# Deferring the bias and router-weight loads, and rebalancing Vector and GpSimd work in the attention prologue and first iteration

A Trainium2 kernel in raw Bass, reviewed for correctness before it was run.

## The reference

~~~python
import numpy as np
import jax
import jax.numpy as jnp
def _softmax(x, axis=-1):
    return jax.nn.softmax(x, axis=axis)
def _gelu(x):
    return jax.nn.gelu(x, approximate=True)
def _silu(x):
    return jax.nn.silu(x)
def _sigmoid(x):
    return jax.nn.sigmoid(x)
def _layernorm(x, axis=-1, eps=1e-05):
    m = jnp.mean(x, axis=axis, keepdims=True)
    v = jnp.var(x, axis=axis, keepdims=True)
    return (x - m) / jnp.sqrt(v + eps)
def _scatter_add(tgt, idx, src, axis=0):
    return tgt.at[idx].add(src)
def _segment_sum(src, seg, n):
    return jax.ops.segment_sum(src, seg, n)
kernel_name = 'mk_xattn_ffn_d1_seqx_r2_e5b600'
def setup_inputs(seed: int=0):
    np.random.seed(seed)
    _w = jnp.asarray
    def _rec_inputs():
        import jax
        import jax.numpy as jnp
        _rk = jax.random.key(seed)
        x = 7.22e-05 + 1 * jax.random.normal(jax.random.fold_in(_rk, 1), (16, 224, 512), jnp.float32)
        _lenS = 224 - jax.random.randint(jax.random.fold_in(_rk, 7), (16,), 0, max(1, 224 // 4) + 1, jnp.int32)
        _lenS2 = 750 - jax.random.randint(jax.random.fold_in(_rk, 8), (16,), 0, max(1, 750 // 4) + 1, jnp.int32)
        _ctx_768P = jax.random.normal(jax.random.fold_in(_rk, 11), (16, 16, 384), jnp.float32)
        _ctx_768c = jax.random.dirichlet(jax.random.fold_in(_rk, 511), 0.3 * jnp.ones((16,), jnp.float32), (16, 750))
        _ctx_768t = jnp.einsum('bsk,bkd->bsd', _ctx_768c, _ctx_768P)
        _ctx_768t = _ctx_768t * jax.lax.rsqrt(jnp.mean(jnp.square(_ctx_768t)) + 1e-12) * 0.953939
        ctx_768 = -0.000191848 + 0.999787 * (_ctx_768t + 0.3 * jax.random.normal(jax.random.fold_in(_rk, 611), (16, 750, 384), jnp.float32))
        _validS = jnp.arange(224)[None, :] < _lenS[:, None]
        _validS2 = jnp.arange(750)[None, :] < _lenS2[:, None]
        _causal = jnp.tril(jnp.ones((224, 224), dtype=bool))
        mask_BxS2_bk0 = jnp.logical_not(jnp.broadcast_to(_validS2[:, :], (16, 750)))
        return (x, ctx_768, mask_BxS2_bk0)
    x, ctx_768, mask_BxS2_bk0 = _rec_inputs()
    def _L0_xattn_setup():
        import jax, jax.numpy as jnp
        import numpy as np
        HEADS = 8
        DIM_HEAD = 64
        QUERY_DIM = 512
        CONTEXT_DIM = 384
        INNER = HEADS * DIM_HEAD
        key = jax.random.key(seed)
        ks = jax.random.split(key, 8)
        b, n, j = (4, 1024, 1024)
        x = jax.random.normal(ks[0], (b, n, QUERY_DIM), dtype=jnp.float32)
        context = jax.random.normal(ks[1], (b, j, CONTEXT_DIM), dtype=jnp.float32)
        mask = jax.random.randint(ks[2], (b, j), 0, 2).astype(jnp.bool_)
        W_q = jax.random.normal(ks[3], (QUERY_DIM, INNER), dtype=jnp.float32) / np.sqrt(QUERY_DIM)
        W_k = jax.random.normal(ks[4], (CONTEXT_DIM, INNER), dtype=jnp.float32) / np.sqrt(CONTEXT_DIM)
        W_v = jax.random.normal(ks[5], (CONTEXT_DIM, INNER), dtype=jnp.float32) / np.sqrt(CONTEXT_DIM)
        W_o = jax.random.normal(ks[6], (INNER, QUERY_DIM), dtype=jnp.float32) / np.sqrt(INNER)
        b_o = jax.random.normal(ks[7], (QUERY_DIM,), dtype=jnp.float32) * 0.01
        return {'x': x, 'context': context, 'mask': mask, 'W_q': W_q, 'W_k': W_k, 'W_v': W_v, 'W_o': W_o, 'b_o': b_o}
    _L0_xattn_all = _L0_xattn_setup()
    _L0_xattn_in = {k: v for k, v in _L0_xattn_all.items() if k in ('W_q', 'W_k', 'W_v', 'W_o', 'b_o')}
    del _L0_xattn_all
    def _L0_ffn_setup():
        import jax, jax.numpy as jnp
        import numpy as np
        import math
        EMBED_DIM = 512
        FFN_DIM = 2048
        N_EXPERTS = 8
        TOP_K = 2
        CAP_FACTOR = 1.25
        key = jax.random.key(seed)
        k0, k1, k2, k3 = jax.random.split(key, 4)
        B, S = (4, 1024)
        x = jax.random.normal(k0, (B, S, EMBED_DIM), dtype=jnp.float32)
        Wr = jax.random.normal(k1, (EMBED_DIM, N_EXPERTS), dtype=jnp.float32) * 0.02
        W1 = jax.random.normal(k2, (N_EXPERTS, EMBED_DIM, FFN_DIM), dtype=jnp.float32) * 0.02
        W2 = jax.random.normal(k3, (N_EXPERTS, FFN_DIM, EMBED_DIM), dtype=jnp.float32) * 0.02
        return {'x': x, 'Wr': Wr, 'W1': W1, 'W2': W2}
    _L0_ffn_all = _L0_ffn_setup()
    _L0_ffn_in = {k: v for k, v in _L0_ffn_all.items() if k in ('Wr', 'W1', 'W2')}
    del _L0_ffn_all
    return {'x': x, 'ctx_768': ctx_768, 'mask_BxS2_bk0': mask_BxS2_bk0, 'L0_xattn_W_q': _L0_xattn_in['W_q'], 'L0_xattn_W_k': _L0_xattn_in['W_k'], 'L0_xattn_W_v': _L0_xattn_in['W_v'], 'L0_xattn_W_o': _L0_xattn_in['W_o'], 'L0_xattn_b_o': _L0_xattn_in['b_o'], 'L0_ffn_Wr': _L0_ffn_in['Wr'], 'L0_ffn_W1': _L0_ffn_in['W1'], 'L0_ffn_W2': _L0_ffn_in['W2']}
def reference(x, ctx_768, mask_BxS2_bk0, L0_xattn_W_q, L0_xattn_W_k, L0_xattn_W_v, L0_xattn_W_o, L0_xattn_b_o, L0_ffn_Wr, L0_ffn_W1, L0_ffn_W2):
    import jax
    import jax.numpy as jnp
    def _L0_xattn_ref(x, context, mask, W_q, W_k, W_v, W_o, b_o):
        import jax, jax.numpy as jnp
        import numpy as np
        HEADS = 8
        DIM_HEAD = 64
        QUERY_DIM = 512
        CONTEXT_DIM = 384
        INNER = HEADS * DIM_HEAD
        b, n, _ = x.shape
        j = context.shape[1]
        scale = DIM_HEAD ** (-0.5)
        q = (x @ W_q).reshape(b, n, HEADS, DIM_HEAD)
        k = (context @ W_k).reshape(b, j, HEADS, DIM_HEAD)
        v = (context @ W_v).reshape(b, j, HEADS, DIM_HEAD)
        sim = jnp.einsum('bihd,bjhd->bhij', q, k) * scale
        max_neg = -jnp.finfo(sim.dtype).max
        sim = jnp.where(mask[:, None, None, :], sim, max_neg)
        attn = jax.nn.softmax(sim, axis=-1)
        out = jnp.einsum('bhij,bjhd->bihd', attn, v).reshape(b, n, INNER)
        return out @ W_o + b_o
    def _L0_ffn_ref(x, Wr, W1, W2):
        import jax, jax.numpy as jnp
        import numpy as np
        import math
        EMBED_DIM = 512
        FFN_DIM = 2048
        N_EXPERTS = 8
        TOP_K = 2
        CAP_FACTOR = 1.25
        B, S, D = x.shape
        t = B * S
        xf = x.reshape(t, D)
        probs = jax.nn.softmax(xf.astype(jnp.float32) @ Wr, axis=-1)
        topk_probs, topk_experts = jax.lax.top_k(probs, TOP_K)
        cap = max(math.ceil(t * TOP_K * CAP_FACTOR / N_EXPERTS), 1)
        y = jnp.zeros_like(xf)
        for e in range(N_EXPERTS):
            mask = topk_experts == e
            gate = jnp.sum(jnp.where(mask, topk_probs, 0.0), axis=-1)
            has = jnp.any(mask, axis=-1)
            g_masked = jnp.where(has, gate, -jnp.inf)
            vals, idx = jax.lax.top_k(g_masked, cap)
            g = jnp.where(jnp.isfinite(vals), vals, 0.0)
            xe = xf[idx]
            h = jax.nn.relu(xe @ W1[e]) @ W2[e]
            y = y.at[idx].add(g[:, None] * h)
        return y.reshape(B, S, D)
    x = x + _L0_xattn_ref(_layernorm(x, axis=-1), ctx_768, mask_BxS2_bk0, L0_xattn_W_q, L0_xattn_W_k, L0_xattn_W_v, L0_xattn_W_o, L0_xattn_b_o)
    x = x + _L0_ffn_ref(_layernorm(x, axis=-1), L0_ffn_Wr, L0_ffn_W1, L0_ffn_W2)
    return x
_drawn_inputs = setup_inputs
def setup_inputs(seed=0):
    import zlib
    import numpy as np
    out = dict(_drawn_inputs(seed))
    spreads = {}
    factors = {'L0_xattn_b_o': 5.494}
    for name, (base, spread) in spreads.items():
        noise = np.random.default_rng([zlib.crc32(name.encode()), seed]).standard_normal(out[name].shape)
        drawn = base * np.exp(spread * noise) if base else spread * noise
        out[name] = jnp.asarray(drawn.astype(out[name].dtype))
    for name, factor in factors.items():
        out[name] = (out[name] * factor).astype(out[name].dtype)
    return out
~~~

## The kernel before

This version passed the check below.

Parts that the change does not touch are left out, as marked.

~~~python
from contextlib import ExitStack
import concourse.bass as bass
from concourse import mybir
F32 = mybir.dt.float32
F32R = mybir.dt.float32r
I32 = mybir.dt.int32
U32 = mybir.dt.uint32
U8 = mybir.dt.uint8
ALU = mybir.AluOpType
ACT = mybir.ActivationFunctionType
AX = mybir.AxisListType
B, S, D = 16, 224, 512
SK, DC = 750, 384
H, DH = 8, 64
E, F = 8, 2048
NTOK = B * S
CAP = 1120
R = 112
NT = NTOK // R
KC = 125
NKEY = 2 * KC
DCH, CCH = D // 128, DC // 128
HP = H // 2
EPS = 1e-5
BIG = 3.4028234663852886e38
SCALE = -(DH ** -0.5)
NPAIR = B // 2
TP = 4
CAPT = (CAP + 127) // 128
BLK = 3
NBLK = CAPT // BLK
FCH = F // 128
ZCOLS = 128
NDUMP = CAPT * 128
def f32(ap):
    return ap.bitcast(F32)
def wait_unless_first(engine, sem, value):
    if not isinstance(value, int) or value > 0:
        engine.wait_ge(sem, value)
def held(engine, passed, sem, value):
    engine.wait_ge(sem, value)
    engine.sem_inc(passed, 1)
def preamble(nc, T, A):
    with ExitStack() as ctx:
        mrow = ctx.enter_context(nc.sbuf_tensor("mask_rows", [B, SK], U8))
        m01 = ctx.enter_context(nc.sbuf_tensor("mask_any", [B, 4], F32))
        flag_ps = ctx.enter_context(nc.psum_tensor("flag_ps", [128, 512], F32))
        sem = lambda n: ctx.enter_context(nc.semaphore(n))
        b_in, mask_in, cleared, ident_done = sem("b_in"), sem("mask_in"), sem("cleared"), sem("ident_done")
        flag_step, flag_sum, filled = sem("flag_step"), sem("flag_sum"), sem("filled")
        block = ctx.enter_context(nc.Block())
        @block.sync
        def _(sp):
            sp.dma_start(mrow[:], A["mask"]).then_inc(mask_in, 16)
            load_front(sp, T, A, 0)
            sp.dma_start(T["bias"][:], A["bo"].rearrange("(a n) -> a n", a=1).partition_broadcast(R)).then_inc(b_in, 16)
            sp.dma_start(T["wr"][:], A["wr"].rearrange("(c p) n -> p c n", p=128)).then_inc(b_in, 16)
            sp.wait_ge(b_in, 32)
        @block.gpsimd
        def _(pool):
            pool.memset(T["ident"][:], 0.0).then_inc(cleared, 1)
            pool.wait_ge(cleared, 1)
            pool.affine_select(out=T["ident"][:], in_=T["ident"][:], compare_op=ALU.not_equal, fill=1.0, base=0,
                               pattern=[[-1, 128]], channel_multiplier=1).then_inc(ident_done, 1)
            pool.memset(T["mhalf"][:], -0.5).then_inc(ident_done, 1)
            pool.memset(T["eps"][:], EPS).then_inc(ident_done, 1)
            pool.memset(T["minus_one"][:], -1.0).then_inc(ident_done, 1)
        @block.vector
        def _(dve):
            nc.vector.memset(T["zrow"][:], 0.0).then_inc(filled, 1)
            nc.vector.memset(T["ones"][:], 1.0).then_inc(filled, 1)
            dve.wait_ge(mask_in, 16)
            nc.vector.tensor_reduce(m01[:, 0:1], mrow[:, 0:SK - NKEY], AX.X, ALU.max).then_inc(flag_step, 1)
            nc.vector.tensor_reduce(m01[:, 1:2], mrow[:, SK - NKEY:SK], AX.X, ALU.max).then_inc(flag_step, 1)
# ... lines 75 to 84 left out
            pe.wait_ge(filled, 2)
            nc.tensor.matmul(flag_ps[0:1, 0:1], m01[:, 2:3], T["ones"][0:B, 0:1], start=True, stop=True).then_inc(flag_sum, 1)
def load_front(sp, T, A, p):
    x = A["x"].rearrange("(q t r) d -> q r t d", t=TP, r=R)[bass.ds(p, 1)]
    sp.dma_start(T["x_sb"][:], x.rearrange("o r t d -> (o r) t d")).then_inc(T["x_in"], 16)
    for b in range(2):
        c = A["ctx"].rearrange("(q b) (c r) d -> q b r c d", b=2, r=KC)[bass.ds(p, 1)]
        sp.dma_start(T["c_sb"][:, 2 * b:2 * b + 2, :],
                     c[:, b, :, SK // KC - 2:SK // KC, :].rearrange("o r c d -> (o r) c d")).then_inc(T["c_in"], 16)
def clear_dump_rows(sp, T, A):
    for a in range(CAPT):
        sp.dma_start(A["out"][NTOK + a * 128:NTOK + (a + 1) * 128, :].rearrange("r (a n) -> r a n", n=ZCOLS),
                     T["zrow"][:].unsqueeze(1).to_broadcast([128, D // ZCOLS, ZCOLS])).then_inc(T["dump_cleared"], 16)
PARTS = {"wk": (0, CCH), "wq": (CCH, DCH), "wv": (CCH + DCH, CCH), "wo": (2 * CCH + DCH, DCH)}
WCH = 2 * (CCH + DCH)
def chunks_before(name):
    return PARTS[name][0] + PARTS[name][1]
NU = 16
def order(text):
    named = []
    for word in text.split():
# ... lines 106 to 108 left out
PE_STEPS = order("""
    t-3 q1 s0 k1 o-4 t-2 o-3 s1 s2 t-1 v0 s3 q2 o-2 o-1 t0 wo0 wo1 s4 v1 wo2 t1 v2 o0 v3 s5 o1 tt0 t2 t3
    s6 s7 tt1 wo3 o2 t4 k2 o3 q3 t5 s8 k3 o4 t6 s9 s10 fc0 o5 tt2 t7 s11 tt3 fx0 o6 fx1 t8
    s12 lg0 o7 fx2 t9 lt0 s13 o8 fc1 t10 fc2 o9 t11 s14 fx3 s15 k0 q0 o10 o11 t12
""")
ACT_STEPS = order("""
    o-4 t-3 q1 k1 t-2 o-3 s0 v0 t-1 o-2 q2 o-1 s1 t0 s2 v1 s3 o0 v2 t1 v3 o1 t2 s4 s5 t3 s6 o2 t4 k2 o3
    s7 q3 t5 k3 s8 o4 fc0 t6 o5 t7 s9 fx0 fx1 t8 s10 s11 fx2 t9 o6 s12 fc1 fc2 o7 t10 t11 fx3 o8 o9
    s13 k0 o10 s14 q0 o11 t12 s15
""")
DVE_STEPS = order("""
    s0 t-3 o-4 q1 s1 k1 t-2 fs0 fs1 t-1 o-3 v0 o-2 fs2 fs3 q2 o-1 s2 wo0 fa0 wo1 t0 s3 o0 v1
    s4 wo2 fp0 ap0 ap1 t1 v2 s5 v3 tt0 ap2 o1 t2 fp1 tt1 o2 fp2 s6 t3 wo3 t4 s7 k2 fp3 o3
    s8 ap3 o4 q3 t5 k3 s9 fc0 tt2 t6 tt3 s10 fx0 s11 t7 s12 fx1 o5 o6 lg0 t8 lt0 fx2 t9
    s13 fc1 fc2 t10 o7 fx3 s14 o8 s15 t11 o9 k0 mb0 o10 q0 t12 o11
""")
POOL_STEPS = order("""
    u0 fl0 u1 tl0 tl1 u2 u3 tl2 u4 u5 u6 tl3 u7 u8 u9 u10 u11 bi0 bi1 u12 u13 u14 bi2 bi3 u15
""")
PE_FIRST = order("""
    s0 s1 q1 s2 k1 v0 s3 t0 v1 s4 t1 o0 v2 s5 t2 o1 v3 q2 s6 t3 o2 k2 s7 t4 o3 q3 s8 t5 o4 k3
    s9 t6 fc0 o5 s10 t7 fc1 o6 fx0 s11 t8 o7 fc2 fx1 s12 t9 o8 fx2 s13 t10 o9 fx3 s14 t11 o10 k0 s15 t12 q0 o11
""")
ACT_FIRST = order("""
    s0 w7 s1 w8 q1 w9 s2 k1 v0 t0 s3 v1 t1 s4 o0 w10 v2 t2 s5 o1 w11 v3 q2 t3 s6 o2 w12 k2 t4 s7 o3 w13 q3 t5 s8 o4 k3
    t6 s9 fc0 o5 t7 s10 fc1 o6 fx0 t8 s11 o7 fc2 fx1 t9 s12 o8 fx2 t10 s13 o9 fx3 t11 s14 o10 k0 t12 s15 q0 o11
""")
DVE_FIRST = order("""
    s0 w7 s1 w8 q1 w9 s2 k1 v0 s3 t0 v1 s4 t1 o0 w10 v2 fs0 s5 t2 o1 w11 v3 fs1 q2 s6 t3 o2 w12 k2 fs2 fs3 s7 t4 fa0 o3 w13 q3
    s8 t5 o4 k3 s9 t6 fc0 fp0 o5 fp1 s10 t7 fc1 fp2 o6 fp3 fx0 s11 t8 o7 fc2 fx1 s12 t9 o8 fx2 s13 t10 o9 fx3 s14 t11 o10 k0
    s15 t12 mb0 q0 o11
""")
POOL_FIRST = order("u0 u1 u2 u3 u4 u5 u6 u7 fl0 u8 u9 u10 u11 bi0 u12 bi1 u13 bi2 u14 bi3 u15")
PE_END = order("t-3 o-4 t-2 o-3 wo0 t-1 o-2 wo1 o-1 wo2 tt0 wo3 tt1 tt2 tt3 lg0 lt0")
ACT_END = order("t-3 o-4 t-2 o-3 t-1 o-2 o-1")
DVE_END = order("t-3 o-4 t-2 o-3 wo0 t-1 o-2 wo1 o-1 ap0 wo2 ap1 tt0 wo3 ap2 tt1 ap3 tt2 tt3 lg0 lt0")
RINGED = ("q", "k", "v", "fx", "fc", "wo", "tt", "lg")
SPLIT = ("fx", "fc", "v", "q", "k")
OF_NEXT = order("fx0 fx1 fx2 fx3 fc0 fc1 fc2 q0 k0 fs0 fs1 fs2 fs3 fa0 fp0 fp1 fp2 fp3 mb0 fl0")
def steps(prev, nxt, first, middle, end):
    if not prev:
        return first
    if nxt is None:
        return end
    return middle if nxt else [x for x in middle if x not in OF_NEXT]
def pe_steps(prev, nxt):
    return steps(prev, nxt, PE_FIRST, PE_STEPS, PE_END)
# ... lines 156 to 159 left out
def pool_steps(prev, nxt):
    return steps(prev, nxt, POOL_FIRST, POOL_STEPS, [])
PRO_ORDER = order("fc0 fc1 fc2 fx0 fx1 fx2 fx3 k0 q0")
SPLIT_AT = {("fx", 0): "wk", ("k", 0): "wq"}
def ring_order(prev, nxt):
    return [x for x in pe_steps(prev, nxt) if x[0] in RINGED]
NPRO, NITER, NFIRST = len(PRO_ORDER), len(ring_order(True, True)), len(ring_order(False, True))
HITER = sum(k in SPLIT for k, _ in ring_order(True, True))
# ... lines 168 to 174 left out
def attention_short(nc, T, A):
    with ExitStack() as ctx:
        def sb(name, shape, dt=F32):
            return ctx.enter_context(nc.sbuf_tensor(name, shape, dt))
        def psum(name):
            return ctx.enter_context(nc.psum_tensor(name, [128, 512], F32))
        def sem(name):
            return ctx.enter_context(nc.semaphore(name))
# ... lines 183 to 192 left out
        P = sb("probs", [R, 4, 2, NKEY])
# ... lines 194 to 199 left out
        NS = len(ring_slots)
# ... lines 201 to 225 left out
        def bank(p, prev, nxt, kind, i):
            first = 0 if p is None or not isinstance(p, int) else ring_start(p)
            return psJ[(first + index(p, prev, nxt, kind, i)) % 2]
        def hi_count(p, prev, nxt, kind, i):
# ... lines 230 to 240 left out
        def _(sp):
# ... lines 242 to 258 left out
            load_mask(0)
            for name, (at, n) in PARTS.items():
                for c in range(at, at + n):
                    if c >= NS:
                        sp.wait_ge(w_lo, c - NS + 1)
                    sp.dma_start(ring_slots[c % NS], A[name][(c - at) * 128:(c - at + 1) * 128, :]).then_inc(w_in[c % NS], 16)
                if name == "wv":
                    load_ahead(0)
                    load_rows(0)
            clear_dump_rows(sp, T, A)
            with sp.Fori(1, NPAIR - 1) as p:
                load_ahead(p)
                rows_out(p, True, True)
                load_rows(p)
            rows_out(NPAIR - 1, True, False)
            load_rows(NPAIR - 1)
            rows_out(NPAIR, True, None)
        @block.gpsimd
        def _(pool):
            def rstd(n, var_sem, mv, rs, e_sem, out_sem, cols):
                pool.wait_ge(var_sem, n)
                nc.gpsimd.tensor_tensor(rs, mv, T["eps"][0:R, 0:cols], ALU.add).then_inc(e_sem, 1)
                pool.wait_ge(e_sem, n)
                nc.gpsimd.tensor_tensor(rs, rs, T["mhalf"][0:R, 0:cols], ALU.pow).then_inc(out_sem, 1)
            def front_ln(n):
                rstd(n, var1, mv1[:, :, 1], rs1[:, :], eps1, rs1_done, TP)
            def tail_ln(p, t):
                rstd(TP * p - TP + t + 1, var2, mv2[:, t, 1:2], rs2[:, t:t + 1], eps2, rs2_done, 1)
            def iteration(p, prev, nxt):
                for kind, i in pool_steps(prev, nxt):
                    if kind == "u":
                        pool.wait_ge(exped, NU * p + i + 1)
                        nc.gpsimd.tensor_tensor(rsum[:, i % 4, :], ssum[:, i % 4, :], T["minus_one"][0:R, :], ALU.pow).then_inc(recip, 1)
                        pool.wait_ge(recip, NU * p + i + 1)
                        nc.gpsimd.tensor_tensor(P[:, i % 4], P[:, i % 4], rsum[:, i % 4, :].unsqueeze(2).to_broadcast([R, 2, NKEY]),
                                                ALU.mult).then_inc(normed, 1)
                    elif kind == "fl":
                        front_ln(p + 2)
                    elif kind == "tl":
                        tail_ln(p, i)
                    else:
                        if i == 0:
                            pool.wait_ge(xr_in, 16 * p + 16)
                        nc.gpsimd.tensor_tensor(xr[:, i, :], xr[:, i, :], T["bias"][:], ALU.add).then_inc(biased, 1)
            front_ln(1)
            for h in range(2):
                nc.gpsimd.memset(f32(qz[h][1][:]), 0.0).then_inc(zeros, 1)
            iteration(0, False, True)
            with pool.Fori(1, NPAIR - 1) as p:
                iteration(p, True, True)
            iteration(NPAIR - 1, True, False)
            for t in range(TP):
                tail_ln(NPAIR, t)
        @block.scalar
        def _(act):
            def split_hi(p, prev, nxt, kind, i):
                act.wait_ge(proj_mm, ring(p, prev, nxt, kind, i) + 1)
                src = bank(p, prev, nxt, kind, i)
                if kind == "fx":
                    nc.scalar.activation(xT[0][:, i, :], src[:, 0:TP * R], ACT.Copy).then_inc(proj_hi, 1)
                elif kind == "fc":
                    nc.scalar.activation(cT[0][:, i, :], src[:, 0:TP * KC], ACT.Copy).then_inc(proj_hi, 1)
                elif kind == "v":
                    nc.scalar.activation(v_sb[0][:, i, :, 0:64], v_half(src, 0), ACT.Copy)
                    nc.scalar.activation(v_sb[0][:, i, :, 128:192], v_half(src, 1), ACT.Copy).then_inc(proj_hi, 1)
                elif kind == "q":
                    for h in range(2):
# ... lines 326 to 336 left out
            def iteration(p, prev, nxt):
                for kind, i in act_steps(prev, nxt):
                    if kind in SPLIT:
                        split_hi(p, prev, nxt, kind, i)
                    elif kind == "s":
                        act.wait_ge(masked, NU * p + i + 1)
                        for it in range(2):
                            e = nc.scalar.activation(P[:, i % 4, it, :], P[:, i % 4, it, :], ACT.Exp,
                                                     bias=nmax[:, i % 4, it:it + 1], scale=-1.0,
                                                     accum_out=ssum[:, i % 4, it:it + 1])
                        e.then_inc(exped, 1)
# ... lines 348 to 356 left out
            for kind, i in PRO_ORDER:
# ... lines 358 to 361 left out
                if kind == "q":
                    act.wait_ge(zeros, 4)
                split_hi(None, False, True, kind, i)
            iteration(0, False, True)
# ... lines 366 to 370 left out
        def _(dve):
# ... lines 372 to 388 left out
            def front_stats(n, t):
                if t == 0:
                    dve.wait_ge(x_in, 16 * n)
                s = nc.vector.bn_stats(st1[:, t, :], x_sb[:, t, :])
                if t == TP - 1:
                    s.then_inc(st1_done, 1)
            def front_aggr(n):
# ... lines 396 to 398 left out
                s.then_inc(var1, 1)
            def front_apply(n, t):
                if t == 0:
                    dve.wait_ge(rs1_done, n)
                s = nc.vector.tensor_scalar(x_sb[:, t, :], x_sb[:, t, :], mv1[:, t, 0:1], rs1[:, t:t + 1],
                                            ALU.subtract, ALU.mult)
                if t == TP - 1:
                    s.then_inc(xn_done, 1)
            def mask_bias(n):
                dve.wait_ge(m_in, 32 * n)
                nc.vector.tensor_scalar(mb[:], m_sb[:], 1.0, BIG, ALU.subtract, ALU.mult).then_inc(mbias, 1)
# ... lines 410 to 428 left out
            def iteration(p, prev, nxt):
                for kind, i in dve_steps(prev, nxt):
# ... lines 431 to 453 left out
                    elif kind == "fp":
                        front_apply(p + 2, i)
                    elif kind == "mb":
                        held(dve, passed, masked, NU * p + NU)
                        mask_bias(p + 2)
                    elif kind == "wo":
                        tail_stats(p, prev, nxt, i)
# ... lines 461 to 472 left out
                        src = bank(p, prev, nxt, "lg", 0)
                        nc.vector.tensor_copy(
                            T["logits"][:, :, bass.ds(p * TP - TP, TP)].rearrange("p e t -> p t e"),
                            src[0:R, TP * R:TP * R + TP * E].rearrange("p (t e) -> p t e", e=E)).then_inc(proj_done, 1)
                    elif kind == "w":
                        split_weight(i)
            for t in range(TP):
                front_stats(1, t)
            front_aggr(1)
            for t in range(TP):
                front_apply(1, t)
            for k in range(2):
                nc.vector.memset(f32(v_sb[k][:, :, :, 64:128]), 0.0).then_inc(zeros, 1)
            mask_bias(1)
            for kind, i in PRO_ORDER:
                if (kind, i) in SPLIT_AT:
                    at, n = PARTS[SPLIT_AT[kind, i]]
                    for c in range(at, at + n):
                        split_weight(c)
                split_lo(None, False, True, kind, i)
            iteration(0, False, True)
            with dve.Fori(1, NPAIR - 1) as p:
                iteration(p, True, True)
            iteration(NPAIR - 1, True, False)
            iteration(NPAIR, True, None)
        @block.tensor
        def _(pe):
# ... lines 500 to 510 left out
            def proj(p, prev, nxt, kind, i, n):
                at = ring(p, prev, nxt, kind, i)
                out = bank(p, prev, nxt, kind, i)
                if p is not None or at >= 2:
                    pe.wait_ge(proj_done, at - 1)
                if p is None and kind in ("q", "k"):
                    pe.wait_ge(w_lo, chunks_before("w" + kind))
                if kind == "v" and not prev:
                    pe.wait_ge(w_lo, chunks_before("wv"))
                if kind == "fx":
                    pe.wait_ge(xn_done, n)
                    for t in range(TP):
                        mm = nc.tensor.transpose(out[:, t * R:(t + 1) * R], x_sb[:, t, i * 128:(i + 1) * 128], ident[0:R, 0:R])
                elif kind == "fc":
                    pe.wait_ge(c_in, 32 * n)
                    for j in range(TP):
                        mm = nc.tensor.transpose(out[:, j * KC:(j + 1) * KC], c_sb[:, j, i * 128:(i + 1) * 128], ident[0:KC, 0:KC])
# ... lines 528 to 533 left out
                elif kind == "k":
                    if i == 0:
                        pe.wait_ge(proj_done, ring(p, prev, nxt, "fc", CCH - 1) + 1)
                    mm = product(out[:, 0:TP * KC], lambda k, c: wk[k][:, c, i * 128:(i + 1) * 128], lambda k, c: cT[k][:, c, :], CCH)
                elif kind == "wo":
# ... lines 539 to 552 left out
            def iteration(p, prev, nxt):
                for kind, i in pe_steps(prev, nxt):
# ... lines 555 to 570 left out
                    elif kind == "t":
                        pe.wait_ge(normed, NU * p + i + 1)
                        if not early:
                            pe.wait_ge(pt_lo, NU * p + i - 1)
                        for c in range(2):
# ... lines 576 to 579 left out
                    elif kind == "o":
# ... lines 581 to 583 left out
                        if i % 2 == 0 and (prev or i >= 4):
                            pe.wait_ge(o_lo, NU // 2 * p + i // 2 - 1)
                        mm = product(psO[(i // 2) % 2][:, 0:S], lambda k, c: v_sb[k][:, 2 * b + c, hp, h * DH:h * DH + 128],
                                     lambda k, c: pT[k][:, i % 2, c * S:(c + 1) * S], 2, first=h == 0, last=h == 1)
                        if h:
# ... lines 589 to 593 left out
                        held(pe, passed, lg_copied, p)
                        for t in range(TP):
                            mm = nc.tensor.transpose(out[0:R, TP * R + t * E:TP * R + (t + 1) * E], lgT[:, t * R:(t + 1) * R], ident[0:E, 0:E])
                        mm.then_inc(lg_t, 1)
            for kind, i in PRO_ORDER:
                if kind == "q":
                    pe.wait_ge(zeros, 4)
                proj(None, False, True, kind, i, 1)
            iteration(0, False, True)
            with pe.Fori(1, NPAIR - 1) as p:
                iteration(p, True, True)
            iteration(NPAIR - 1, True, False)
            iteration(NPAIR, True, None)
GSTEPS = 5 + 2 * H + 2
def general_order():
    out = [("xT", c, 0) for c in range(DCH)] + [("cT", c, 0) for c in range(CCH)] + [("v", j, 0) for j in range(SK // KC)]
    for h in range(H):
        out += [("q", h, 0), ("k", h, 0)]
        for it in range(2):
# ... lines 613 to 616 left out
def attention_general(nc, T, A):
    with ExitStack() as ctx:
        def sb(name, shape, dt=F32):
            return ctx.enter_context(nc.sbuf_tensor(f"g_{name}", shape, dt))
        def sem(name):
            return ctx.enter_context(nc.semaphore(f"g_{name}"))
        NK, HALF = SK // KC, SK // 2
        ORDER = general_order()
        w = sb("w", [128, WCH, D])
        wq, wk, wv, wo = (w[:, PARTS[name][0]:chunks_before(name), :] for name in ("wq", "wk", "wv", "wo"))
        x_sb, xr, xn2, c_sb = sb("x", [R, 2, D]), sb("xr", [R, 2, D]), sb("xn2", [R, 2, D]), sb("c", [KC, NK, DC])
        m_sb, mb, P = sb("m", [R, SK], U8), sb("mask_bias", [R, SK]), sb("probs", [R, SK])
        xT, cT = sb("xT", [128, DCH, 2 * R]), sb("cT", [128, CCH, SK])
        qT, kT, v_sb = sb("qT", [DH, 2 * R]), sb("kT", [DH, SK]), sb("v", [KC, NK, D])
        pT, o_sb, oT, x2T = sb("pT", [KC, NK, R]), sb("o", [R, 2, D]), sb("oT", [128, DCH, R]), sb("x2T", [128, DCH, R])
        nmin, ssum = sb("nmin", [R, 3]), sb("ssum", [R, 2])
        st, mv, rs = sb("st", [R, 2, 6]), sb("mv", [R, 2, 2]), sb("rs", [R, 2])
        ps = [ctx.enter_context(nc.psum_tensor(f"g_ps{i}", [128, 512], F32)) for i in range(2)]
        w_in, x_in, c_in, m_in, xr_in, out_done, xn2_out = (sem("w_in"), sem("x_in"), sem("c_in"), sem("m_in"), sem("xr_in"),
                                                            sem("out_done"), sem("xn2_out"))
        made, taken, step, masked, exped, normed = sem("made"), sem("taken"), sem("step"), sem("masked"), sem("exped"), sem("normed")
# ... lines 638 to 640 left out
        N = len(ORDER)
        TAKEN = N - 2
        block = ctx.enter_context(nc.Block())
        @block.sync
        def _(sp):
            sp.wait_ge(T["x_in"], 16)
            sp.wait_ge(T["c_in"], 32)
            for name, (at, n) in PARTS.items():
                sp.dma_start(w[:, at:at + n, :], A[name].rearrange("(c p) n -> p c n", p=128)).then_inc(w_in, 16)
            clear_dump_rows(sp, T, A)
            with sp.Fori(0, B) as b:
                rows = lambda ap: ap.rearrange("(q t r) d -> q r t d", t=2, r=R)[bass.ds(b, 1)].rearrange("o r t d -> (o r) t d")
                sp.wait_ge(taken, 1 + TAKEN * b)
                sp.dma_start(x_sb[:], rows(A["x"])).then_inc(x_in, 16)
                sp.dma_start(xr[:], rows(A["x"])).then_inc(xr_in, 16)
                sp.dma_start(c_sb[:], A["ctx"].rearrange("q (c r) d -> q r c d", r=KC)[bass.ds(b, 1)]
                             .rearrange("o r c d -> (o r) c d")).then_inc(c_in, 16)
                sp.dma_start(m_sb[:], A["mask"][bass.ds(b, 1), :].partition_broadcast(R)).then_inc(m_in, 16)
                sp.wait_ge(x2_done, 2 * b + 2)
                sp.dma_start(rows(A["out"][0:NTOK, :]), xr[:]).then_inc(out_done, 16)
# ... lines 661 to 663 left out
                held(sp, passed, xn2_out, 16 * b + 16)
        @block.gpsimd
        def _(pool):
            def rstd(n, cols, v, r):
                pool.wait_ge(var, n)
                nc.gpsimd.tensor_tensor(r, v, T["eps"][0:R, 0:cols], ALU.add).then_inc(eps, 1)
                pool.wait_ge(eps, n)
                nc.gpsimd.tensor_tensor(r, r, T["mhalf"][0:R, 0:cols], ALU.pow).then_inc(rs_done, 1)
            with pool.Fori(0, B) as b:
                rstd(3 * b + 1, 2, mv[:, :, 1], rs[:, :])
                for it in range(2):
                    rstd(3 * b + it + 2, 1, mv[:, it, 1:2], rs[:, it:it + 1])
        @block.scalar
        def _(act):
            with act.Fori(0, B) as b:
                for i in range(2 * H):
                    act.wait_ge(masked, 2 * H * b + i + 1)
                    nc.scalar.activation(P[:], P[:], ACT.Exp, bias=nmin[:, 2:3], scale=-1.0, accum_out=ssum[:, 0:1]).then_inc(exped, 1)
        @block.vector
        def _(dve):
            dve.sem_inc(taken, 1)
            with dve.Fori(0, B) as b:
                done = [0]
                def then(ins):
                    done[0] += 1
                    ins.then_inc(step, 1)
                    held(dve, passed, step, GSTEPS * b + done[0])
                dve.wait_ge(m_in, 16 * b + 16)
                then(nc.vector.tensor_scalar(mb[:], m_sb[:], 1.0, BIG, ALU.subtract, ALU.mult))
                dve.wait_ge(x_in, 16 * b + 16)
                for it in range(2):
                    then(nc.vector.bn_stats(st[:, it, :], x_sb[:, it, :]))
# ... lines 696 to 702 left out
                for it in range(2):
                    then(nc.vector.tensor_tensor(xr[:, it, :], xr[:, it, :], T["bias"][:], ALU.add))
                for n, (kind, i, it) in enumerate(ORDER):
                    if kind == "s":
# ... lines 707 to 714 left out
                    elif kind == "v":
                        last = nc.vector.tensor_copy(v_sb[:, i, :], ps[0][0:KC, :])
                    elif kind == "q":
                        last = nc.vector.tensor_copy(qT[:], ps[0][0:DH, 0:2 * R])
# ... lines 719 to 755 left out
                assert done[0] == GSTEPS
        @block.tensor
        def _(pe):
            ident = T["ident"]
            def product(out, stationary, moving, n):
                for c in range(n):
                    mm = nc.tensor.matmul(out, stationary(c), moving(c), start=c == 0, stop=c == n - 1)
                return mm
            pe.wait_ge(w_in, 64)
            with pe.Fori(0, B) as b:
                for n, (kind, i, it) in enumerate(ORDER):
                    pe.wait_ge(taken, 1 + TAKEN * b + sum(k != "wo" for k, _, _ in ORDER[:n]))
                    if kind == "x2T":
                        pe.wait_ge(xn2_done, 2 * b + it + 1)
                    mine = slice(it * R, (it + 1) * R)
                    if kind == "xT":
                        pe.wait_ge(xn_done, 2 * b + 2)
                        for t in range(2):
                            mm = nc.tensor.transpose(ps[0][:, t * R:(t + 1) * R], x_sb[:, t, i * 128:(i + 1) * 128], ident[0:R, 0:R])
                    elif kind == "cT":
                        pe.wait_ge(c_in, 16 * b + 16)
                        for j in range(NK):
                            at = j % (NK // 2) * KC
# ... lines 779 to 795 left out
                    elif kind == "o":
                        mm = product(ps[0][0:R, 0:DH], lambda c: pT[:, c, :], lambda c: v_sb[:, c, i * DH:(i + 1) * DH], NK)
                    elif kind in ("oT", "x2T"):
                        src = o_sb if kind == "oT" else xn2
# ... lines 800 to 803 left out
                    else:
                        mm = product(ps[0][0:R, 0:E], lambda c: x2T[:, c, :], lambda c: T["wr"][:, c, :], DCH)
                    mm.then_inc(made, 1)
def over_experts(ap):
# ... lines 808 to 814 left out
PIECES = 4
WPAIRS = FCH // 2
EARLY = 2
# ... lines 818 to 870 left out
def router(nc, T, A):
    with ExitStack() as ctx:
        def sb(name, shape, dt=F32):
            return ctx.enter_context(nc.sbuf_tensor(name, shape, dt))
        def sem(name):
            return ctx.enter_context(nc.semaphore(name))
        W = {"rank": sb("rank", [R, E, NT]), "rest": sb("rest", [R, E, NT]), "eq": sb("eq", [R, E, NT]),
# ... lines 878 to 882 left out
        ps = ctx.enter_context(nc.psum_tensor("count_ps", [128, 512], F32))
# ... lines 884 to 891 left out
        @block.gpsimd
        def _(pool):
            nc.gpsimd.iota(rank_i[:], pattern=[[-1, E], [0, NT]], base=E, channel_multiplier=0).then_inc(iotas, 1)
            nc.gpsimd.iota(id_i[:], pattern=[[R, NT]], base=0, channel_multiplier=1).then_inc(iotas, 1)
            nc.gpsimd.iota(iota_i[:], pattern=[[1, 128]], base=0, channel_multiplier=0).then_inc(iotas, 1)
            nc.gpsimd.iota(iota_t[:], pattern=[[128, CAPT + 1]], base=0, channel_multiplier=0).then_inc(iotas, 1)
            nc.gpsimd.iota(dump_i[:], pattern=[[128, CAPT]], base=NTOK, channel_multiplier=1).then_inc(iotas, 1)
            nc.gpsimd.memset(T["ones_m"][:], 1.0).then_inc(consts, 1)
            nc.gpsimd.memset(T["after"][:], 1.0).then_inc(consts, 1)
            nc.gpsimd.memset(T["not_first"][:], 1.0).then_inc(consts, 1)
            pool.wait_ge(consts, 3)
            nc.gpsimd.affine_select(out=T["after"][:], in_=T["after"][:], compare_op=ALU.is_gt, fill=0.0, base=0,
                                    pattern=[[1, R]], channel_multiplier=-1).then_inc(consts, 1)
            nc.gpsimd.memset(T["not_first"][:, :, 0:1], 0.0).then_inc(consts, 1)
        @block.vector
        def _(dve):
# ... lines 908 to 945 left out
def threshold(nc, T):
    with ExitStack() as ctx:
        def sb(name, shape, dt=F32):
            return ctx.enter_context(nc.sbuf_tensor(name, shape, dt))
        def sem(name):
            return ctx.enter_context(nc.semaphore(name))
# ... lines 952 to 954 left out
        ps = ctx.enter_context(nc.psum_tensor("th_ps", [128, 512], F32))
        step, part, counted, ranked = sem("th_step"), sem("th_part"), sem("th_counted"), sem("th_ranked")
        gate_step, shifted, exped, marks, placed = sem("th_gate"), sem("th_shifted"), sem("th_exped"), sem("th_marks"), sem("th_placed")
        BITS = 30
        SETUP, PER = 2, 7
# ... lines 960 to 1010 left out
        @block.gpsimd
        def _(pool):
            pool.wait_ge(placed, 1)
        @block.scalar
        def _(act):
# ... lines 1016 to 1020 left out
TILES = ((0, 1, 8), (2, 3, 7), (4, 5, 6))
NBLOCKS = E * NBLK
GROUP = 4
GROUPS = NT // GROUP
SLOT_STEPS = 4
EVEN = CAPT + 1
TURN_AT = 8
def tile_rows(k, t):
    return min(128, CAP - TILES[k][t] * 128)
def experts(nc, T, A):
    with ExitStack() as ctx:
        def sb(name, shape, dt=F32):
            return ctx.enter_context(nc.sbuf_tensor(name, shape, dt))
        def psum(name):
            return ctx.enter_context(nc.psum_tensor(name, [128, 512], F32))
        def sem(name):
            return ctx.enter_context(nc.semaphore(name))
# ... lines 1038 to 1077 left out
        @block.gpsimd
        def _(pool):
            def gather(n):
                e, k = divmod(n, NBLK)
                if k == 0:
                    pool.wait_ge(ids_ready, e + 1)
                if n:
                    pool.wait_ge(x_mm, DCH * n)
                for t in range(BLK):
                    m, c = tile_rows(k, t), TILES[k][t]
# ... lines 1088 to 1090 left out
            def scatter(n):
                e, k = divmod(n, NBLK)
                for t in range(BLK):
                    m, c = tile_rows(k, t), TILES[k][t]
                    pool.wait_ge(y_done, BLK * n + t + 1)
                    nc.gpsimd.indirect_dma_start(
                        out=A["out"], out_offset=bass.IndirectOffsetOnAxis(ap=sid[e % 2][0:m, c:c + 1].bitcast(U32), axis=0),
# ... lines 1098 to 1128 left out
        def _(dve):
# ... lines 1130 to 1207 left out
            for bank in (*psH, psY[BLK - 1]):
                s = nc.vector.memset(bank[:], 0.0)
            s.then_inc(cleared, 1)
            gate_steps = [0]
            def then_gate(ins):
# ... lines 1213 to 1248 left out
        def _(pe):
# ... lines 1250 to 1322 left out
            for c in range(DCH):
                turn(0, c)
            pe.wait_ge(cleared, 1)
            hidden(0, 0, BLK)
            full = more(0)
# ... lines 1328 to 1336 left out
def persistent(nc, ctx):
    sb = lambda name, shape, dt=F32: ctx.enter_context(nc.sbuf_tensor(name, shape, dt))
# ... lines 1339 to 1343 left out
def routing(nc, ctx):
    sb = lambda name, shape, dt=F32: ctx.enter_context(nc.sbuf_tensor(name, shape, dt))
    xg, ys = sb("xg", [128, BLK, D]), sb("ys", [128, BLK, D])
    table = lambda of, i: of[0:R, i // 2, i % 2 * E * NT:(i % 2 + 1) * E * NT].rearrange("p (e t) -> p e t", e=E)
    return {
# ... lines 1349 to 1357 left out
        "psI": ctx.enter_context(nc.psum_tensor("psI", [128, 512], F32)),
    }
def expert_weights(nc, T, ctx):
    T["w1"] = [ctx.enter_context(nc.sbuf_tensor(f"w1_{k}", [128, DCH, F], F32R)) for k in ("hi", "lo")]
    T["w2"] = [ctx.enter_context(nc.sbuf_tensor(f"w2_{k}", [128, FCH, D], F32R)) for k in ("hi", "lo")]
    T["stage"] = ctx.enter_context(nc.sbuf_tensor("stage", [128, 2, PIECES, 512], F32))
    T["w_in"] = [ctx.enter_context(nc.semaphore(f"w_in{i}")) for i in range(2)]
    T["w_hi_done"], T["w_lo_done"] = (ctx.enter_context(nc.semaphore(f"w_split_{k}")) for k in ("hi", "lo"))
def flag_value(nc, T):
    return nc.values_load(T["flag"][0:1, 0:1], min_val=0, max_val=1, skip_runtime_bounds_check_because="it is a comparison's result")
def build(nc, x, ctx, mask, wq, wk, wv, wo, bo, wr, w1, w2, out):
    A = dict(x=x.rearrange("b s d -> (b s) d"), ctx=ctx, mask=mask.bitcast(U8).rearrange("(b k) -> b k", b=B), wq=wq, wk=wk, wv=wv, wo=wo,
             bo=bo, wr=wr, w1=w1, w2=w2, out=out)
    A["xn2"] = nc.dram_tensor("xn2_rows", [NTOK, D], F32, kind="Internal").ap()
    with ExitStack() as stack:
        T = persistent(nc, stack)
        T["dump_cleared"] = stack.enter_context(nc.semaphore("dump_cleared"))
        with ExitStack() as att:
            sb = lambda name, shape, dt=F32: att.enter_context(nc.sbuf_tensor(name, shape, dt))
            T["w_hi"], T["w_lo"] = sb("w_hi", [128, WCH, D], F32R), sb("w_lo", [128, WCH, D], F32R)
            T["bias"], T["wr"] = sb("bias", [R, D]), sb("wr", [128, DCH, E])
            T["zrow"] = sb("zrow", [128, ZCOLS])
            T["x_sb"], T["c_sb"] = sb("x_sb", [R, TP, D]), sb("c_sb", [KC, TP, DC])
            T["x_in"], T["c_in"] = (att.enter_context(nc.semaphore(n)) for n in ("x_in", "c_in"))
            preamble(nc, T, A)
            with nc.If(flag_value(nc, T) == 0):
                attention_general(nc, T, A)
            with nc.Else():
                attention_short(nc, T, A)
        T |= routing(nc, stack)
        expert_weights(nc, T, stack)
        router(nc, T, A)
        with nc.If(flag_value(nc, T) == 1):
            threshold(nc, T)
        experts(nc, T, A)
_INS = ["x", "ctx_768", "mask_BxS2_bk0", "L0_xattn_W_q", "L0_xattn_W_k", "L0_xattn_W_v", "L0_xattn_W_o", "L0_xattn_b_o",
        "L0_ffn_Wr", "L0_ffn_W1", "L0_ffn_W2"]
def kernel(**inputs):
# ... lines 1396 to 1401 left out
    for name in _INS:
# ... lines 1403 to 1406 left out
        args.append(nc.dram_tensor(f"in_{name}_dram", a.shape, _mybir.dt.from_np(a.dtype), kind="ExternalInput").ap())
    out = nc.dram_tensor("out_0_dram", (NTOK + NDUMP, D), _mybir.dt.float32, kind="ExternalOutput").ap()
# ... lines 1409 to 1412 left out
~~~

## The change

The change shortens the start of the kernel. The loads of `bias` and `wr` leave the preamble, where Sync waited for them, and are issued behind the attention weights, with waits on a longer-lived `b_in` at their first readers. On the Vector engine the first layernorm apply and the mask bias move behind the first context splits, and the zero fills of `v_sb` go to GpSimd. In the first iteration the next pair's layernorm statistics and apply are scheduled earlier, so that they are ready well before the `fx` transposes.

~~~diff
--- before.py
+++ after.py
@@ -45,18 +45,15 @@
         mrow = ctx.enter_context(nc.sbuf_tensor("mask_rows", [B, SK], U8))
         m01 = ctx.enter_context(nc.sbuf_tensor("mask_any", [B, 4], F32))
         flag_ps = ctx.enter_context(nc.psum_tensor("flag_ps", [128, 512], F32))
         sem = lambda n: ctx.enter_context(nc.semaphore(n))
-        b_in, mask_in, cleared, ident_done = sem("b_in"), sem("mask_in"), sem("cleared"), sem("ident_done")
+        mask_in, cleared, ident_done = sem("mask_in"), sem("cleared"), sem("ident_done")
         flag_step, flag_sum, filled = sem("flag_step"), sem("flag_sum"), sem("filled")
         block = ctx.enter_context(nc.Block())
         @block.sync
         def _(sp):
             sp.dma_start(mrow[:], A["mask"]).then_inc(mask_in, 16)
             load_front(sp, T, A, 0)
-            sp.dma_start(T["bias"][:], A["bo"].rearrange("(a n) -> a n", a=1).partition_broadcast(R)).then_inc(b_in, 16)
-            sp.dma_start(T["wr"][:], A["wr"].rearrange("(c p) n -> p c n", p=128)).then_inc(b_in, 16)
-            sp.wait_ge(b_in, 32)
         @block.gpsimd
         def _(pool):
             pool.memset(T["ident"][:], 0.0).then_inc(cleared, 1)
             pool.wait_ge(cleared, 1)
@@ -90,8 +87,11 @@
     for b in range(2):
         c = A["ctx"].rearrange("(q b) (c r) d -> q b r c d", b=2, r=KC)[bass.ds(p, 1)]
         sp.dma_start(T["c_sb"][:, 2 * b:2 * b + 2, :],
                      c[:, b, :, SK // KC - 2:SK // KC, :].rearrange("o r c d -> (o r) c d")).then_inc(T["c_in"], 16)
+def load_bias(sp, T, A):
+    sp.dma_start(T["bias"][:], A["bo"].rearrange("(a n) -> a n", a=1).partition_broadcast(R)).then_inc(T["b_in"], 16)
+    sp.dma_start(T["wr"][:], A["wr"].rearrange("(c p) n -> p c n", p=128)).then_inc(T["b_in"], 16)
 def clear_dump_rows(sp, T, A):
     for a in range(CAPT):
         sp.dma_start(A["out"][NTOK + a * 128:NTOK + (a + 1) * 128, :].rearrange("r (a n) -> r a n", n=ZCOLS),
                      T["zrow"][:].unsqueeze(1).to_broadcast([128, D // ZCOLS, ZCOLS])).then_inc(T["dump_cleared"], 16)
@@ -133,13 +133,13 @@
     s0 w7 s1 w8 q1 w9 s2 k1 v0 t0 s3 v1 t1 s4 o0 w10 v2 t2 s5 o1 w11 v3 q2 t3 s6 o2 w12 k2 t4 s7 o3 w13 q3 t5 s8 o4 k3
     t6 s9 fc0 o5 t7 s10 fc1 o6 fx0 t8 s11 o7 fc2 fx1 t9 s12 o8 fx2 t10 s13 o9 fx3 t11 s14 o10 k0 t12 s15 q0 o11
 """)
 DVE_FIRST = order("""
-    s0 w7 s1 w8 q1 w9 s2 k1 v0 s3 t0 v1 s4 t1 o0 w10 v2 fs0 s5 t2 o1 w11 v3 fs1 q2 s6 t3 o2 w12 k2 fs2 fs3 s7 t4 fa0 o3 w13 q3
-    s8 t5 o4 k3 s9 t6 fc0 fp0 o5 fp1 s10 t7 fc1 fp2 o6 fp3 fx0 s11 t8 o7 fc2 fx1 s12 t9 o8 fx2 s13 t10 o9 fx3 s14 t11 o10 k0
+    s0 w7 s1 w8 q1 w9 s2 k1 v0 s3 t0 v1 s4 t1 o0 w10 v2 fs0 fs1 s5 t2 o1 w11 v3 fs2 fs3 q2 fa0 s6 t3 o2 w12 k2 s7 t4 o3 w13 q3
+    fp0 fp1 s8 t5 o4 k3 fp2 fp3 s9 t6 fc0 o5 s10 t7 fc1 o6 fx0 s11 t8 o7 fc2 fx1 s12 t9 o8 fx2 s13 t10 o9 fx3 s14 t11 o10 k0
     s15 t12 mb0 q0 o11
 """)
-POOL_FIRST = order("u0 u1 u2 u3 u4 u5 u6 u7 fl0 u8 u9 u10 u11 bi0 u12 bi1 u13 bi2 u14 bi3 u15")
+POOL_FIRST = order("u0 u1 u2 u3 u4 u5 fl0 u6 u7 u8 u9 u10 u11 bi0 u12 bi1 u13 bi2 u14 bi3 u15")
 PE_END = order("t-3 o-4 t-2 o-3 wo0 t-1 o-2 wo1 o-1 wo2 tt0 wo3 tt1 tt2 tt3 lg0 lt0")
 ACT_END = order("t-3 o-4 t-2 o-3 t-1 o-2 o-1")
 DVE_END = order("t-3 o-4 t-2 o-3 wo0 t-1 o-2 wo1 o-1 ap0 wo2 ap1 tt0 wo3 ap2 tt1 ap3 tt2 tt3 lg0 lt0")
 RINGED = ("q", "k", "v", "fx", "fc", "wo", "tt", "lg")
@@ -264,8 +264,9 @@
                     sp.dma_start(ring_slots[c % NS], A[name][(c - at) * 128:(c - at + 1) * 128, :]).then_inc(w_in[c % NS], 16)
                 if name == "wv":
                     load_ahead(0)
                     load_rows(0)
+            load_bias(sp, T, A)
             clear_dump_rows(sp, T, A)
             with sp.Fori(1, NPAIR - 1) as p:
                 load_ahead(p)
                 rows_out(p, True, True)
@@ -298,12 +299,16 @@
                         tail_ln(p, i)
                     else:
                         if i == 0:
                             pool.wait_ge(xr_in, 16 * p + 16)
+                            if not prev:
+                                pool.wait_ge(T["b_in"], 32)
                         nc.gpsimd.tensor_tensor(xr[:, i, :], xr[:, i, :], T["bias"][:], ALU.add).then_inc(biased, 1)
             front_ln(1)
             for h in range(2):
                 nc.gpsimd.memset(f32(qz[h][1][:]), 0.0).then_inc(zeros, 1)
+            for k in range(2):
+                nc.gpsimd.memset(f32(v_sb[k][:, :, :, 64:128]), 0.0).then_inc(zeros, 1)
             iteration(0, False, True)
             with pool.Fori(1, NPAIR - 1) as p:
                 iteration(p, True, True)
             iteration(NPAIR - 1, True, False)
@@ -478,14 +483,14 @@
                         split_weight(i)
             for t in range(TP):
                 front_stats(1, t)
             front_aggr(1)
-            for t in range(TP):
-                front_apply(1, t)
-            for k in range(2):
-                nc.vector.memset(f32(v_sb[k][:, :, :, 64:128]), 0.0).then_inc(zeros, 1)
-            mask_bias(1)
             for kind, i in PRO_ORDER:
+                if (kind, i) == ("fc", 2):
+                    for t in range(TP):
+                        front_apply(1, t)
+                if (kind, i) == ("k", 0):
+                    mask_bias(1)
                 if (kind, i) in SPLIT_AT:
                     at, n = PARTS[SPLIT_AT[kind, i]]
                     for c in range(at, at + n):
                         split_weight(c)
@@ -599,8 +604,9 @@
                 if kind == "q":
                     pe.wait_ge(zeros, 4)
                 proj(None, False, True, kind, i, 1)
             iteration(0, False, True)
+            pe.wait_ge(T["b_in"], 32)
             with pe.Fori(1, NPAIR - 1) as p:
                 iteration(p, True, True)
             iteration(NPAIR - 1, True, False)
             iteration(NPAIR, True, None)
@@ -646,8 +652,9 @@
             sp.wait_ge(T["x_in"], 16)
             sp.wait_ge(T["c_in"], 32)
             for name, (at, n) in PARTS.items():
                 sp.dma_start(w[:, at:at + n, :], A[name].rearrange("(c p) n -> p c n", p=128)).then_inc(w_in, 16)
+            load_bias(sp, T, A)
             clear_dump_rows(sp, T, A)
             with sp.Fori(0, B) as b:
                 rows = lambda ap: ap.rearrange("(q t r) d -> q r t d", t=2, r=R)[bass.ds(b, 1)].rearrange("o r t d -> (o r) t d")
                 sp.wait_ge(taken, 1 + TAKEN * b)
@@ -681,8 +688,9 @@
                     nc.scalar.activation(P[:], P[:], ACT.Exp, bias=nmin[:, 2:3], scale=-1.0, accum_out=ssum[:, 0:1]).then_inc(exped, 1)
         @block.vector
         def _(dve):
             dve.sem_inc(taken, 1)
+            dve.wait_ge(T["b_in"], 32)
             with dve.Fori(0, B) as b:
                 done = [0]
                 def then(ins):
                     done[0] += 1
@@ -761,8 +769,9 @@
                 for c in range(n):
                     mm = nc.tensor.matmul(out, stationary(c), moving(c), start=c == 0, stop=c == n - 1)
                 return mm
             pe.wait_ge(w_in, 64)
+            pe.wait_ge(T["b_in"], 32)
             with pe.Fori(0, B) as b:
                 for n, (kind, i, it) in enumerate(ORDER):
                     pe.wait_ge(taken, 1 + TAKEN * b + sum(k != "wo" for k, _, _ in ORDER[:n]))
                     if kind == "x2T":
@@ -1377,9 +1386,9 @@
             T["w_hi"], T["w_lo"] = sb("w_hi", [128, WCH, D], F32R), sb("w_lo", [128, WCH, D], F32R)
             T["bias"], T["wr"] = sb("bias", [R, D]), sb("wr", [128, DCH, E])
             T["zrow"] = sb("zrow", [128, ZCOLS])
             T["x_sb"], T["c_sb"] = sb("x_sb", [R, TP, D]), sb("c_sb", [KC, TP, DC])
-            T["x_in"], T["c_in"] = (att.enter_context(nc.semaphore(n)) for n in ("x_in", "c_in"))
+            T["x_in"], T["c_in"], T["b_in"] = (att.enter_context(nc.semaphore(n)) for n in ("x_in", "c_in", "b_in"))
             preamble(nc, T, A)
             with nc.If(flag_value(nc, T) == 0):
                 attention_general(nc, T, A)
             with nc.Else():
~~~

## The check

The check is the build for the chip, then a run in the instruction-level simulator with its race detector on. The run must end, and the outputs must be finite and agree with the reference within bounds. The ways it can end:

A. it passes
B. a data race: two accesses to the same memory (SBUF, PSUM or DRAM) that nothing orders, a PSUM bank conflict among them
C. a semaphore race: a wait that different increments can meet, or an increment or clear that is not ordered with a wait and can change what the wait sees
D. deadlock or hang: instructions wait on each other for ever, whether the build finds the cycle, the simulator stops, or the run times out
E. NaN or inf turns up in an output or on the way
F. wrong values: finite, but they differ from the reference by more than the check allows
G. a read of memory that was never written or still holds another tile's data, or an access out of bounds
H. the build refuses the kernel: no space, an operand or instruction that the hardware rules do not allow, or a check of the builder such as low-precision accumulation
I. the chip stops the program with an error

## The review, before the run

**`bias` and `wr` (the main risk).** The preamble block used to guarantee both before attention began. Now `load_bias` adds 16 + 16 to `T["b_in"]`, and every added wait asks for the full 32.

- Short path, `bias`: the visible reader is GpSimd's `bi` step. At `i == 0` with `not prev` it waits 32, and `POOL_FIRST` reaches `bi0` only after `u11`. Later trips follow in program order.
- Short path, `wr`: it is needed at `lg0`. `PE_FIRST` holds no `lg`, and `pe.wait_ge(T["b_in"], 32)` stands before the `Fori`.
- General path: Vector adds `T["bias"]`, PE multiplies by `T["wr"]`, and both wait before their loops.

A reader of `wr` on another engine in an omitted line would break this. None is visible.

**Can `b_in` block?** Sync issues `load_bias` after weight chunk 13, which needs `w_lo >= 14 - NS`. Vector passes `w13` right after `o3`, well before `s11`. GpSimd reaches `bi0` only after `u11`, which needs `s11`. There is no cycle. In the general path `load_bias` precedes the loop and waits only on preamble loads.

**Lifetime of `b_in`.** It lives beside `x_in` and `c_in` in `att`. All its increments are waited for before the attention block ends in either branch.

**Prologue on Vector.** The order is now stats, aggregate, `fc0`, `fc1`, `front_apply(1)`, `fc2`, `fx0` and onward.
- PE needs no `proj_done` for ring entries 0 and 1. `fc2` needs 1, which the `fc0` split gives.
- `fx0` needs `proj_done` 2 and `xn_done` 1, and both come earlier in Vector order.
- GpSimd's `front_ln(1)` needs only `var1`. No cycle.

**`mask_bias(1)` before `k0`.** It needs `m_in` 32, and `load_mask(0)` is issued ahead of all weights. `s0` reads `mb` after the `k0` and `q0` splits, whose `proj_done` feeds the PE scores. That matches the loop, where `mb0` stands before `q0`. Refilling `m_sb` must wait on `mbias`; the loop already needs that wait, because `mb0` comes after `fx3`.

**Zero fills.** `zeros` still totals 4, now all from GpSimd: two for `qz`, two for `v_sb`. ACT and PE wait 4 before `q0`. Columns 64:128 are disjoint from the value writes at 0:64 and 128:192. Vector's later `v` splits are also ordered through ACT's wait and `proj_hi`. Only SBUF is touched, which GpSimd may write, in the same F32 view as the `qz` fill.

**First iteration.** `fs0` keeps its position after `v2`, so its `x_in` 32 wait is no tighter than before.
- `fl0` now follows `u5` and waits `var1` 2 from `fa0`, just before Vector's `s6`.
- Before `fa0`, Vector needs `t2`, `o1`, `v3` and `q2`. The PE part needs `normed` 3, while GpSimd has delivered 6. `u5` needs `s5`, which precedes `fa0` on Vector.
- `u6` needs `s6`, after `fa0`. `fp0` needs `rs1_done` 2, available after `fl0`.

No cycle. All `fs`, `fa`, `fp`, `s`, `t`, `o` and `w` steps are still present once. The order of ringed steps on Vector is unchanged, so `proj_done` counts and the two PSUM banks still match PE order.

**Reuse.**
- `st1`: the second statistics follow the `rs1_done` 1 wait, so the first aggregate has read it.
- `mv1` and `rs1`: the `front_apply(1)` reads finish before `xn_done`. PE's `fx` waits for that, and Vector waits on `fx` before `fa0`. GpSimd rewrites `rs1` only after `var1` 2.
- `x_sb`: in-place apply still follows `rs1_done`, which follows the statistics. PE's transposes wait on `xn_done`.

**Preamble end.** `x_sb` and `c_sb` may still be in flight. Readers wait on `x_in` and `c_in`, and `mrow` is still covered by `mask_in`.

**Numerics.** No arithmetic changes.

Least trusted: the moved `bias`/`wr` readiness in the short path, because some readers sit in omitted code.

A 88%, B 4%, C 2%, D 3%, E 0.5%, F 0.5%, G 1%, H 0.5%, I 0.5%

Forecast: A

## The result

The version passed the check. It also gave the right result on a Trainium2 chip.

## Which parts matter

Each of these was run through the same check:

- the change without its part at lines 49 to 58 (from `b_in, mask_in, cleared, ident_done = sem("b_in"), sem("mask_in"), sem(`) of the kernel before: was refused by the build ("AssertionError: semaphore name "b_in" already allocated /   line 1421, in kernel: build(nc, *args, out) /   line 1394, in build: preamble(nc, T, A)")
- the change without its part at lines 306 to 488 (from `iteration(0, False, True)`) of the kernel before: passed the check

## Why

**`bias` and `wr` after leaving the preamble.** Sync's part of the preamble used to end with `sp.wait_ge(b_in, 32)`. Now the reader waits.

- Short path, `bias`: the first `bi0` on GpSimd passes `pool.wait_ge(T["b_in"], 32)`. Only `iteration(0, False, True)` has `prev` false. Later adds follow in GpSimd program order.
- Short path, `wr`: `PE_FIRST` has no `lg`, and PE waits for 32 before its `Fori`.
- General path: Vector and PE each wait for 32 before their loops.

The two loads add 16 each, so 32 is the whole count. The Trainium skill, "DMA: Bandwidth & Descriptors", says increments of DMAs sharing a semaphore can mix, and only the full count shows that the data landed. A wait for 16 could be met by parts of both loads (not run).

**The name `b_in`.** `T["b_in"]` is allocated before `preamble` is called. With the preamble's part left out, the build refused: `semaphore name "b_in" already allocated`. With the new one named `b_in`, removing or renaming the old semaphore is therefore required.

**`b_in` cannot block the start.** Sync issues `load_bias` after the last weight chunk, number 13, whose slot needs a split count of 14 − `NS`. Vector runs `w13` after `o3`, before `s11`. GpSimd reaches `bi0` after `u11`, so the loads are not waiting on `bi0`.

**Vector prologue.** PE projects `fc0`, `fc1`, `fc2`, `fx0`. The first two need no `proj_done`; `fc2` needs 1 and `fx0` needs 2. `fx0` also waits for `xn_done` 1. Vector places `front_apply(1, t)` before `fc2`, hence before its split of `fx0`. A slip that put the apply after that split would deadlock: the split waits for PE's `fx0`, which waits for an apply still behind the split (not run).

**Zero fills.** `zeros` still reaches 4: two `qz` and two `v_sb` fills, now all on GpSimd, against `wait_ge(zeros, 4)` on ACT and PE. The fills take columns 64:128; ACT writes 0:64 and 128:192. Removing the old fills but forgetting the new ones would leave 2 against 4, a hang (not run).

The change without the part from the first GpSimd `iteration(0, False, True)` through the Vector prologue passed too. That leaves the fills, the apply and the mask bias in their old places. Both arrangements passed the check, so this part is scheduling and not a repair.

**First iteration.** Vector now runs `fa0` after `q2`, before `s6`, and GpSimd runs `fl0` after `u5`. Before `fa0`, Vector needs up to `t2`. PE's `t2` waits for `normed` 3, which `u0` to `u2` supply before `fl0`. Had `fl0` been placed directly before `u2`, GpSimd would wait for `fa0`, Vector would still be at `t2`, and PE would wait for `u2` behind `fl0` (not run). On reuse, `rs1` is rewritten only after `var1` 2, and the prologue's applies finish before that through `xn_done` and `fx`.

**Not settled.** No run removes one of the new `b_in` waits, so none shows which is needed. No output says which side of the `flag_value` branch ran, so the other attention path may be unexercised. Some waits, such as those inside `load_ahead`, are in omitted lines. No timing is shown.

## On a chip

The version also gave the right result on a Trainium2 chip, for the inputs tried there. A simulator pass leaves open DMA arrival times, which on the chip can differ between engines and runs; that rests on the skill page "DMA: Bandwidth & Descriptors", and the code answers it by waiting for the full 32. The attention path that the inputs do not select stays open, as no output shown says which one ran.

## The review in hindsight

The forecast of A was right. The step that decided it was following each reader of `bias` and `wr` to a new wait: "every added wait asks for the full 32". The second was checking that Sync can reach `load_bias` without needing `bi0`, by placing `w13` before `s11` on Vector.

The prologue and first-iteration arguments were worked with counts: `fc2` needs `proj_done` 1, `fx0` needs 2, and `t2` needs `normed` 3. They agree with the passing run, and the passing variant with the old prologue supports treating that move as free scheduling.

Two points were passed over. The review discussed the lifetime of `b_in` without noting that the builder refuses a semaphore name that is already allocated, so it did not say that, with the new one also named `b_in`, removing or renaming the preamble's own was compulsory; the refused variant shows that. It also did not say that only one side of the branch may run under the check, so its reasoning on the general path may stand without a run.

## What to carry to other kernels

When a load's wait is moved from a shared prologue to its readers, list every reading engine on every branch and check that each waits, itself or through another engine's signal, for the full count of all DMAs whose increments can mix on that semaphore. When the semaphore gets a longer life, remove or rename the old allocation; here the builder refused a second semaphore of the same name.

When steps move within one engine's order, check each against the other engines' positions with real semaphore values. If the change without that move also passes, the move was not needed to pass that check.
